# A change to a kernel

A Trainium2 kernel in raw Bass. Each change is traced through the code before it is run; then its result is given, and at the end why.

## The inputs

From the reference program:

~~~python
kernel_name = 'mk_vit_tower_d2_tok_img1024_r4_66972a'
~~~

The reference program's inputs, by name, type and shape:

~~~text
x: float32 [64, 3, 96, 96]
L0_tok_cls_token: float32 [1, 1, 256]
L0_tok_cls_pos_embedding: float32 [1, 1, 256]
L0_tok_ln1_g: float32 [768]
L0_tok_ln1_b: float32 [768]
L0_tok_W: float32 [768, 256]
L0_tok_bias: float32 [256]
L0_tok_ln2_g: float32 [256]
L0_tok_ln2_b: float32 [256]
L0_attn_wq: float32 [256, 256]
L0_attn_bq: float32 [256]
L0_attn_wk: float32 [256, 256]
L0_attn_bk: float32 [256]
L0_attn_wv: float32 [256, 256]
L0_attn_bv: float32 [256]
L0_attn_wp: float32 [256, 256]
L0_attn_bp: float32 [256]
L0_ffn_w1: float32 [1024, 256]
L0_ffn_conv_w: float32 [1024, 1, 3]
L0_ffn_conv_b: float32 [1024]
L0_ffn_w2: float32 [256, 1024]
L1_attn_Wq: float32 [256, 256]
L1_attn_bq: float32 [256]
L1_attn_Wk: float32 [256, 256]
L1_attn_bk: float32 [256]
L1_attn_Wv: float32 [256, 256]
L1_attn_bv: float32 [256]
L1_attn_Wo: float32 [256, 256]
L1_attn_bo: float32 [256]
L1_attn_rel_bias: float32 [257, 16]
L1_ffn_Wr: float32 [256, 16]
L1_ffn_br: float32 [16]
L1_ffn_W1: float32 [16, 256, 512]
L1_ffn_b1: float32 [16, 512]
L1_ffn_W2: float32 [16, 512, 256]
L1_ffn_b2: float32 [16, 256]
~~~

## The kernel

This version passes the check below. Parts that the changes do not touch are left out, as marked.

~~~python
from contextlib import ExitStack
import numpy as np
import concourse.bass as bass
from concourse import mybir
F32 = mybir.dt.float32
BF16 = mybir.dt.bfloat16
U32 = mybir.dt.uint32
I32 = mybir.dt.int32
ALU = mybir.AluOpType
ACT = mybir.ActivationFunctionType
AX = mybir.AxisListType
P = 128
# ... lines 13 to 15 left out
T = NP + 1
D = 256
FP = C * PATCH * PATCH
KF = FP // P
H, DH = 16, 16
QH = 64 // DH
FH = 1024
MH = FH // P
# ... lines 24 to 27 left out
NB = B // NI
CTX = 2
ITERS = NB // CTX
NT = NI * T
# ... lines 32 to 34 left out
NPB = NI * NP
RP = NPB // J
# ... lines 37 to 40 left out
GK = GH * T
PR = 64 + T
# ... lines 43 to 70 left out
def build(nc, d, out):
# ... lines 72 to 77 left out
    with ExitStack() as ctx:
# ... lines 79 to 83 left out
        k.ones = sb("ones", [P, P])
        k.xn = sb("xn", [R, COLS, XW])
        k.logits = sb("logits", [R, COLS, E])
        k.ps = ctx.enter_context(nc.psum_tensor("ps", [P, 8, 512], F32))
        with ExitStack() as tower_ctx:
# ... lines 89 to 103 left out
            k.w1 = sbt("w1", [P, 2, FH], BF16)
# ... lines 105 to 112 left out
def setup_embed(nc, ctx, sem, d, k, h0, xs_d, weighted_d, b1_d, b2_d):
    def sb(name, shape, dt=F32):
        return ctx.enter_context(nc.sbuf_tensor(name, shape, dt))
    wp = sb("wp", [P, KF, D])
    wc = sb("wc", [P, KF, D + 1])
    g1, b1 = sb("g1", [P, KF]), sb("b1", [P, KF])
    mean_w = sb("mean_w", [P, P])
    bias_row = sb("bias_row", [1, D])
    out_bias = sb("out_bias", [RP, D])
    g2, b2, pos = sb("g2", [RP, D]), sb("b2", [RP, D]), sb("pos", [RP, J, D])
# ... lines 123 to 125 left out
    wt = [sb("w1_raw", [P, 2 * FH]), sb("w2_raw", [P, MH * D])]
    wq = [sb("w1_round", [P, 2 * FH]), sb("w2_round", [P, MH * D])]
    wsum, wscale = sb("wsum", [P, 2]), sb("wscale", [P, 2])
# ... lines 129 to 131 left out
    rows = lambda v, n: v.unsqueeze(0).broadcast_to([n, D])
    front_loads = [
        (wp[:, :, :], d.W.rearrange("(k p) n -> p k n", p=P)), (g1[:, :], d.ln1_g), (b1[:, :], d.ln1_b),
        (bias_row[:, :], d.tok_bias.unsqueeze(0))]
    mid_loads = [
        (wt[0][:, :].rearrange("p (k n) -> p k n", k=2), d.w1T.rearrange("(k p) n -> p k n", p=P)),
        (wt[1][:, :].rearrange("p (k n) -> p k n", k=MH), d.w2T.rearrange("(k p) n -> p k n", p=P)),
        (g2[:, :], rows(d.ln2_g, RP)), (b2[:, :], rows(d.ln2_b, RP)), (pos[:, :, :], d.pos),
        (cls[:, :], rows(d.cls, B)), (cls_pos[:, :], rows(d.cls_pos, B)), (eb[0][:, :], d.b1), (eb[1][:, :], d.b2),
        (k.ident[:, :], d.ident), (filler[:, :, :], d.filler)]
    late_loads = [
        (k.rot[:, :], d.rot), (k.cos[:, :], d.cos), (k.sin[:, :], d.sin), (k.head_mask[:, :], d.head_mask),
        (k.value_mask[:, :], d.value_mask), (k.conv[:, :, :], d.conv),
        (k.wr[:, :, :], d.Wr.rearrange("(k p) n -> p k n", p=P)), (k.br[:, :], d.br.unsqueeze(0).broadcast_to([P, E])),
        (k.attn[0].bias[:, :], d.causal)]
    for l in range(2):
        for n in range(4):
            late_loads.append((k.attn[l].w[:, n, :, :], d.attn_w[l][n].rearrange("(k p) n -> p k n", p=P)))
        for dst, src in zip((k.attn[l].qb, k.attn[l].kb, k.attn[l].vb), d.attn_b[l]):
            late_loads.append((dst[:, :], src))
        late_loads.append((k.attn[l].ob[:, :], rows(d.attn_ob[l], P)))
    front_loaded, mid_loaded, late_loaded = sem("front_loaded"), sem("mid_loaded"), sem("late_loaded")
    rel_loaded, filled = sem("rel_loaded"), sem("filled")
    ones_set, zero_set, rel_clear = sem("ones_set"), sem("zero_set"), sem("rel_clear")
    gained, mean_mm, centred, bias_mm = sem("gained"), sem("mean_mm"), sem("centred"), sem("bias_mm")
    pos_done, cls_done, rel_done = sem("pos_done"), sem("cls_done"), sem("rel_done")
    wsum_done, wsum_mm, wq_step = sem("wsum_done"), sem("wsum_mm"), sem("wq_step")
    split, split_out = sem("split"), sem("split_out")
    q_scaled = sem("q_scaled")
    def start_loads(sp):
        for dst, src in front_loads:
            sp.dma_start(dst, src).then_inc(front_loaded, 16)
    def fill_dram(sp):
# ... lines 165 to 170 left out
        sp.dma_start(weighted_d[0:2 * COLS * R, :].rearrange("(a b) n -> a b n", b=J * R)[:, J * R - 1, :],
                     zero[0:2 * NB, :]).then_inc(filled, 16)
        sp.wait_ge(mid_loaded, 16 * len(mid_loads))
        for s in range(2):
            sp.dma_start(xs_d[0:SLOTS, :].rearrange("(a s p) n -> p s a n", s=2, p=P)[:, s, :, :],
                         filler[:, s:s + 1, :].broadcast_to([P, TILES // 2, XW])).then_inc(filled, 16)
        sp.dma_start(xs_d[SLOTS:NROWS, :], filler[:, 0, :]).then_inc(filled, 16)
        sp.wait_ge(cls_done, 1)
        sp.dma_start(h0[0:B * T, :].rearrange("(b t) n -> b t n", t=T)[:, 0, :], cls[:, :]).then_inc(filled, 16)
        for n, dst in enumerate((b1_d, b2_d)):
            for i in range(3):
                sp.wait_ge(split, 5 * n + (1, 3, 5)[i])
                sp.dma_start(dst[i, :].rearrange("(e n) -> e n", e=E), ebp[n][i][:, :]).then_inc(split_out, 16)
    def start_gpsimd(g):
        g.memset(mean_w[:, :], 1.0 / FP).then_inc(ones_set, 1)
        g.memset(k.ones[:, :], 1.0).then_inc(ones_set, 1)
        g.memset(k.half[:, :], -0.5).then_inc(ones_set, 1)
        g.memset(rel_rev[:, :, :], 0.0).then_inc(rel_clear, 1)
        g.memset(zero[:, :], 0.0).then_inc(zero_set, 1)
    def reverse_rel(g):
        g.wait_ge(rel_loaded, 32)
        rr = rel_rev[:, :, :]
        back = bass.AP(rr.tensor, T - 1, [list(rr.ap[0]), [T, H], [-1, T]])
        g.tensor_copy(k.attn[1].bias[:, :].rearrange("p (h t) -> p h t", h=H), back).then_inc(rel_done, 1)
    def start_vector(v):
        v.wait_ge(front_loaded, 16 * len(front_loads))
        for i in range(KF):
            v.tensor_scalar(wc[:, i, 0:D], wp[:, i, :], g1[:, i:i + 1], None, ALU.mult).then_inc(gained, 1)
        v.memset(wc[:, :, D:D + 1], 1.0).then_inc(gained, 1)
        v.wait_ge(mean_mm, 1)
        v.tensor_tensor(wc[:, :, 0:D], wc[:, :, 0:D], k.ps[:, 0, 0:D].unsqueeze(1).broadcast_to([P, KF, D]),
                        ALU.subtract).then_inc(centred, 1)
        v.wait_ge(mid_loaded, 16 * len(mid_loads))
# ... lines 204 to 216 stand in the diff
        v.reciprocal(k.wunit[:, :], wscale[:, :]).then_inc(wq_step, 1)
    def small_vector(v):
        v.tensor_add(cls[:, :], cls[:, :], cls_pos[:, :]).then_inc(cls_done, 1)
        v.tensor_copy(k.ident_bf[:, :], k.ident[:, :]).then_inc(cls_done, 1)
        for n in range(2):
            v.tensor_copy(ebp[n][0][:, :], eb[n][:, :]).then_inc(split, 1)
            v.wait_ge(split, 5 * n + 1)
            v.tensor_tensor(ebr[n][:, :], eb[n][:, :], ebp[n][0][:, :], ALU.subtract).then_inc(split, 1)
            v.wait_ge(split, 5 * n + 2)
            v.tensor_copy(ebp[n][1][:, :], ebr[n][:, :]).then_inc(split, 1)
            v.wait_ge(split, 5 * n + 3)
            v.tensor_tensor(ebr[n][:, :], ebr[n][:, :], ebp[n][1][:, :], ALU.subtract).then_inc(split, 1)
            v.wait_ge(split, 5 * n + 4)
            v.tensor_copy(ebp[n][2][:, :], ebr[n][:, :]).then_inc(split, 1)
    TCOLS = 2 * FH // ITERS
    def ternary(v, it):
        part = bass.ds(it * TCOLS, TCOLS)
        w_done = (k.w1[:, :, :].rearrange("p k n -> p (k n)"), k.w2[:, :, :].rearrange("p k n -> p (k n)"))
        for n in range(2):
            v.tensor_scalar(wq[n][:, part], wt[n][:, part], wscale[:, n:n + 1], MAGIC, ALU.mult, ALU.add)\
                .then_inc(wq_step, 1)
        v.wait_ge(wq_step, it * 6 + 5)
        for n in range(2):
            v.tensor_scalar(wq[n][:, part], wq[n][:, part], MAGIC, -1.0, ALU.subtract, ALU.max).then_inc(wq_step, 1)
        v.wait_ge(wq_step, it * 6 + 7)
        for n in range(2):
            v.tensor_scalar(w_done[n][:, part], wq[n][:, part], 1.0, None, ALU.min).then_inc(wq_step, 1)
    def start_tensor(t):
        t.wait_ge(ones_set, 3)
        t.wait_ge(gained, KF)
        for i in range(KF):
# ... lines 248 to 256 stand in the diff
        c = Bag()
        c.s = s
        c.x = sb(f"x{s}", [P, KF, NPB])
        c.xx = sb(f"xx{s}", [P, KF, NPB])
        c.z = sb(f"z{s}", [RP, J, D])
        c.tok = sb(f"tok{s}", [RP, J, D])
        c.mean, c.var, c.rstd = (sb(f"{n}{s}", [RP, J]) for n in ("e_mean", "e_var", "e_rstd"))
        c.st, c.mv = sb(f"e_st{s}", [RP, J, 6]), sb(f"e_mv{s}", [RP, J, 2])
        c.x_loaded, c.squared, c.prod_mm = sem(f"x_loaded{s}"), sem(f"squared{s}"), sem(f"prod_mm{s}")
        c.norm, c.powers, c.stored = sem(f"e_norm{s}"), sem(f"e_powers{s}"), sem(f"stored{s}")
        c.paired = sem(f"paired{s}")
        c.z_done, c.tok_done = sem(f"z_done{s}"), sem(f"tok_done{s}")
        cs.append(c)
    ps = k.ps
    NORM = 9
    PIECES = 10
    def pieces(j):
        r, end = RP * j, RP * (j + 1)
        while r < end:
            n = min(end, (r // NP + 1) * NP) - r
            yield r - RP * j, n, r // NP, r % NP
            r += n
    with nc.Block() as block:
        @block.sync
        def _(sp):
            def load(c, it):
                sp.dma_start(c.x[:, :, :], d.x[:, bass.ds(it * (CTX * NPB) + c.s * NPB, NPB)]
                             .rearrange("(k p) n -> p k n", p=P)).then_inc(c.x_loaded, 16)
# ... lines 285 to 290 stand in the diff
                    if not last:
                        sp.wait_ge(c.prod_mm, it + 1)
                        load(c, it + 1)
                for c in cs:
                    sp.wait_ge(c.tok_done, it + 1)
                    for j in range(J):
                        for row, n, img, s in pieces(j):
                            sp.dma_start(h0[bass.ds(it * (CTX * NI * T) + ((c.s * NI + img) * T + 1 + s), n), :],
                                         c.tok[row:row + n, j, :]).then_inc(c.stored, 16)
            with sp.Fori(0, ITERS - 1) as it:
                body(it, False)
            body(ITERS - 1, True)
            for c in cs:
                sp.wait_ge(c.stored, 16 * PIECES * ITERS)
            sp.wait_ge(filled, 16 * 6)
# ... lines 306 to 321 stand in the diff
        @block.tensor
        def _(t):
            def products(c, it, first):
                t.wait_ge(c.x_loaded, it * 16 + 16)
                if not first:
                    t.wait_ge(c.z_done, it)
                for j in range(J):
                    for i in range(KF):
                        t.matmul(ps[0:RP, 4 * c.s + j, 0:D + 1], c.x[:, i, RP * j:RP * j + RP], wc[:, i, :],
                                 start=(i == 0), stop=(i == KF - 1))
                t.wait_ge(c.paired, it + 1)
                for j in range(J):
                    for i in range(KF // 2):
                        mm = t.matmul(ps[0:RP, 4 * c.s + 3, j:j + 1], c.xx[:, i, RP * j:RP * j + RP],
                                      k.ones[:, 0:1], start=(i == 0), stop=(i == KF // 2 - 1))
                mm.then_inc(c.prod_mm, 1)
# ... lines 338 to 349 stand in the diff
        @block.gpsimd
        def _(g):
            def pair(c, it, first):
                g.wait_ge(c.squared, it * KF + KF)
                g.tensor_tensor(c.xx[:, 0:KF // 2, :], c.xx[:, 0:KF // 2, :], c.xx[:, KF // 2:KF, :], ALU.add)\
                    .then_inc(c.paired, 1)
            def power(c, it, n):
                g.wait_ge(c.norm, it * NORM + (4, 7)[n])
                g.tensor_tensor(c.rstd[:, :], c.var[:, :], k.half[0:RP, :], ALU.pow).then_inc(c.powers, 1)
            def block_steps(c, it, first, then):
                power(c, it, 0)
                power(c, it, 1)
                then()
                g.wait_ge(c.norm, it * NORM + 9)
                if not first:
                    g.wait_ge(c.stored, it * (16 * PIECES))
                g.tensor_tensor(c.tok[:, :, :], c.z[:, :, :], pos[:, :, :], ALU.add).then_inc(c.tok_done, 1)
            a, b = cs
            start_gpsimd(g)
            pair(a, 0, True)
            g.wait_ge(pos_done, 1)
            block_steps(a, 0, True, lambda: pair(b, 0, True))
            block_steps(b, 0, True, lambda: pair(a, 1, False))
            reverse_rel(g)
            with g.Fori(1, ITERS - 1) as it:
                block_steps(a, it, False, lambda: pair(b, it, False))
                block_steps(b, it, False, lambda: pair(a, it + 1, False))
            last = ITERS - 1
            block_steps(a, last, False, lambda: pair(b, last, False))
            block_steps(b, last, False, lambda: None)
        @block.vector
        def _(v):
            def variance(c, it):
                sums = ps[0:RP, 4 * c.s:4 * c.s + J, D:D + 1].rearrange("p j o -> p (j o)")
                squares = ps[0:RP, 4 * c.s + 3, 0:J]
                v.wait_ge(c.prod_mm, it + 1)
                v.tensor_scalar(c.mean[:, :], sums, 1.0 / FP, None, ALU.mult).then_inc(c.norm, 1)
                v.wait_ge(c.norm, it * NORM + 1)
                v.scalar_tensor_tensor(c.mean[:, :], c.mean[:, :], -1.0, c.mean[:, :], ALU.mult, ALU.mult)\
                    .then_inc(c.norm, 1)
                v.wait_ge(c.norm, it * NORM + 2)
                v.scalar_tensor_tensor(c.var[:, :], squares, 1.0 / FP, c.mean[:, :], ALU.mult, ALU.add)\
                    .then_inc(c.norm, 1)
                v.wait_ge(c.norm, it * NORM + 3)
                v.tensor_scalar(c.var[:, :], c.var[:, :], EPS, None, ALU.add).then_inc(c.norm, 1)
            def project(c, it, first):
                v.wait_ge(c.powers, it * 2 + 1)
                if not first:
                    v.wait_ge(c.tok_done, it)
                for j in range(J):
                    zj = v.scalar_tensor_tensor(c.z[:, j, :], ps[0:RP, 4 * c.s + j, 0:D], c.rstd[:, j:j + 1],
                                                out_bias[:, :], ALU.mult, ALU.add)
                zj.then_inc(c.z_done, 1)
                v.wait_ge(c.z_done, it + 1)
                for j in range(J):
                    st = v.bn_stats(c.st[:, j, :], c.z[:, j, :])
                st.then_inc(c.norm, 1)
                v.wait_ge(c.norm, it * NORM + 5)
                v.nop(nofuse=True)
                for j in range(J):
                    mv = v.bn_aggr(c.mv[:, j, :], c.st[:, j, :])
                mv.then_inc(c.norm, 1)
                v.wait_ge(c.norm, it * NORM + 6)
                v.tensor_scalar(c.var[:, :], c.mv[:, :, 1:2].rearrange("p j o -> p (j o)"), EPS, None, ALU.add)\
                    .then_inc(c.norm, 1)
            def normalise(c, it):
                v.wait_ge(c.powers, it * 2 + 2)
                for j in range(J):
                    zj = v.tensor_scalar(c.z[:, j, :], c.z[:, j, :], c.mv[:, j, 0:1], c.rstd[:, j:j + 1],
                                         ALU.subtract, ALU.mult)
                zj.then_inc(c.norm, 1)
# ... lines 421 to 441 stand in the diff
    SIGNALS = dict(
        h_loaded=16, base_stored=16,
        ln=16,
        ln_power=4, xt_mm=3, xt=3,
        qk_mm=8, q0=4, rope_mm=4, rope_cos=4, rope_sin=4, rope_sum=4, q1=4, keys=4,
        v_mm=4, v_ev=4, vt_mm=8, values=8,
        score_mm=8, biased=8, row_max=8, shifted=8, prob=8, probt_mm=8, probt=8, pv_mm=8, inv_sum=8, y=8,
        yt_mm=8, yt=8, proj_mm=2, h_bias=2, h_attn=2,
        quant=7,
        xq_mm=1, xq=1, unit_mm=1, unit=1, hid_mm=8, hid=8, mid=8, left=8, right=8, silu=8, pad=1,
        hidt_mm=3, quant2=24,
        hq_mm=3, hq=3, out_mm=3, h_ffn=3,
        logit_mm=1, logit=1, xn_kept=1, base=1)
    assert 2 * len(SIGNALS) < 200
    cs = []
    for s in range(CTX):
        c = Bag()
        c.s, c.sem = s, {n: sem(f"{n}_{s}") for n in SIGNALS}
        c.ps = k.ps[:, 4 * s:4 * s + 4, :]
        c.h, c.hb, c.xh, c.qf = (sb(f"{n}{s}", [R, J, D]) for n in ("h", "hb", "xh", "qf"))
        c.h_in = sb(f"h_in{s}", [R, J, D])
        c.base = c.qf
        c.st, c.mv = sb(f"st{s}", [R, J, 6]), sb(f"mv{s}", [R, J, 2])
        c.var, c.rstd = sb(f"var{s}", [R, J]), sb(f"rstd{s}", [R, J])
        c.xt = sb(f"xt{s}", [P, 2, NTP])
        c.qt = sb(f"qt{s}", [P, 2, NT])
        c.v = sb(f"v{s}", [GK, NI, H, DV])
        c.sc2 = sb(f"sc{s}", [P, 2, HT])
        c.mx2, c.rs = sb(f"mx{s}", [P, 2, H]), sb(f"rs{s}", [P, H])
        c.pt = sb(f"pt{s}", [GK, G, PR])
# ... lines 472 to 476 left out
        words = max(4 * NT * 3 + 2 * NI * GK + 2 * NI * QH * T,
                    2 * MH * NTP + FH + FH // 2 + MH * NTP // 2 + NTP + NTP)
# ... lines 479 to 494 left out
        c.qf2 = take(FH)
        c.qb2 = take(FH // 2, dt=BF16)
# ... lines 497 to 499 left out
        cs.append(c)
# ... lines 501 to 503 left out
    img_bc = lambda table: table[:, :].unsqueeze(1).broadcast_to([P, NI, T])
    bft = lambda bank: bank.bitcast(BF16)
    LENGTH = dict(project0=30.0, attend0=38.0, ffn=50.0, project1=26.0, attend1=40.0)
    STAGES = tuple(LENGTH)
    def run(eng, stage):
# ... lines 509 to 524 left out
        first, last = STAGES[0], STAGES[-1]
        together(stages(cs[0], [(n, 0) for n in STAGES]),
                 stages(cs[1], [(n, 0) for n in STAGES[:-1]], LENGTH[first]))
        with eng.Fori(1, ITERS) as it:
            together(stages(cs[0], [(n, it) for n in STAGES]),
                     stages(cs[1], [(last, it - 1)] + [(n, it) for n in STAGES[:-1]]))
        together(stages(cs[1], [(last, ITERS - 1)]))
    PAIR_SPAN = NPAIR + 2.5
    def sync_program(sp):
# ... lines 534 to 541 left out
        a, b = cs
        def body(it, first, last):
            for c in cs:
                if c is b and not first:
                    store(b, it - 1)
                if not last:
                    wait(sp, c, it, "h_bias", 1)
                    load(c, it + 1)
            store(a, it)
        load(a, 0)
        load(b, 0)
        body(0, True, False)
        with sp.Fori(1, ITERS - 1) as it:
            body(it, False, False)
        body(ITERS - 1, False, True)
        store(b, ITERS - 1)
        for c in cs:
            sp.wait_ge(c.sem["base_stored"], 16 * (ITERS + 1))
    def vector_program(v):
        for c in cs:
# ... lines 562 to 584 left out
        def normalise(c, it, n):
            wait(v, c, it, "ln_power", n + 1)
            h = c.h_in if n == 0 else c.h
            for j in range(J):
                xj = v.tensor_scalar(c.xh[:, j, :], h[:, j, :], c.mv[:, j, 0:1], c.rstd[:, j:j + 1],
                                     ALU.subtract, ALU.mult)
            xj.then_inc(c.sem["ln"], 1)
        def rotate(c, it):
            for i in range(4):
                yield 0.42 + 0.04 * i
                wait(v, c, it, "rope_mm", i + 1)
                v.tensor_tensor(c.rn[:, i, :].rearrange(images, i=NI), c.ps[:, i, 0:NT].rearrange(images, i=NI),
                                img_bc(k.sin), ALU.mult).then_inc(c.sem["rope_sin"], 1)
            for i in range(4):
# ... lines 599 to 601 left out
                dst = c.qt[:, i, 0:NT] if i < 2 else c.rn[:, i, :]
                v.tensor_tensor(dst, c.rc[:, i, :], c.rn[:, i, :], ALU.add).then_inc(c.sem["rope_sum"], 1)
        def spread_keys(c, it, l):
            for f in range(2):
                yield 0.69 + 0.04 * f
                wait(v, c, it, *(("rope_sum", 3 + f) if l == 0 else ("q1", 3 + f)))
                for o in range(QH):
                    kd = v.tensor_scalar(c.kd[:, f, :, o, :], c.rn[:, 2 + f, :].rearrange(images, i=NI),
                                         k.head_mask[:, o:o + 1], None, ALU.mult)
                kd.then_inc(c.sem["keys"], 1)
        def values(c, it, l):
            for q in range(4):
                yield 0.8 + 0.05 * q
                wait(v, c, it, "vt_mm", 4 * l + q + 1)
                src = c.ps[0:GK, (q + 2) % 4, :].rearrange("p (i h n) -> p i h n", i=2, h=H)
                for i in range(2):
                    vv = v.tensor_tensor(c.v[:, 2 * q + i, :, 0:DH], src[:, i, :, :],
                                         k.value_mask[:, :].unsqueeze(2).broadcast_to([GK, H, DH]), ALU.mult)
# ... lines 620 to 633 left out
        def divide(c, it, q):
# ... lines 635 to 640 left out
            v.tensor_tensor(c.y[0:PR, :].rearrange("p (h n) -> p h n", h=H), ysum[:, :, 0:DH],
                            c.rs[0:PR, :].unsqueeze(2).broadcast_to([PR, H, DH]), ALU.mult).then_inc(c.sem["y"], 1)
# ... lines 643 to 648 left out
        def quantise_input(c, it):
# ... lines 650 to 660 left out
            v.tensor_scalar(c.am[:, :], c.am[:, :], 127.0, None, ALU.mult).then_inc(c.sem["quant"], 1)
            step(4)
            v.reciprocal(c.unit_in[:, :], c.am[:, :]).then_inc(c.sem["quant"], 1)
            for j in range(J):
                qj = v.tensor_scalar(c.qf[:, j, :], c.xh[:, j, :], c.am[:, j:j + 1], MAGIC, ALU.mult, ALU.add)
# ... lines 666 to 668 left out
        def hidden(c, it, m):
# ... lines 670 to 673 left out
            v.tensor_tensor(c.t0[:, m, 0:NT], c.ps[:, (m + 2) % 4, 0:NT], c.unit[:, 0:NT], ALU.mult)\
                .then_inc(c.sem["hid"], 1)
        def convolve_left(c, it, m):
# ... lines 677 to 679 left out
            v.scalar_tensor_tensor(am[:, :, 1:T], tm[:, :, 0:T - 1], k.conv[:, m, 0:1], am[:, :, 1:T],
                                   ALU.mult, ALU.add).then_inc(c.sem["left"], 1)
        def convolve_right(c, it, m):
# ... lines 683 to 685 left out
            v.scalar_tensor_tensor(am[:, :, 0:T - 1], tm[:, :, 1:T], k.conv[:, m, 2:3], am[:, :, 0:T - 1],
                                   ALU.mult, ALU.add).then_inc(c.sem["right"], 1)
        def quantise_hidden(c, it, j):
            src = c.ps[0:R, 2 * (j % 2):2 * (j % 2) + 2, :].rearrange("p b n -> p (b n)")
# ... lines 690 to 692 left out
            v.tensor_reduce(c.am2[:, :], src, AX.X, ALU.max, apply_absolute_value=True).then_inc(c.sem["quant2"], 1)
# ... lines 694 to 698 left out
            v.tensor_scalar(c.am2[:, :], c.am2[:, :], 127.0, None, ALU.mult).then_inc(c.sem["quant2"], 1)
            step(4)
            v.reciprocal(c.unit2[:, j:j + 1], c.am2[:, :]).then_inc(c.sem["quant2"], 1)
            v.tensor_scalar(c.qf2[0:R, :], src, c.am2[:, :], MAGIC, ALU.mult, ALU.add).then_inc(c.sem["quant2"], 1)
# ... lines 703 to 706 left out
            v.tensor_tensor(c.unit2[:, j:j + 1], c.unit2[:, j:j + 1], k.wunit[0:R, 1:2], ALU.mult)\
                .then_inc(c.sem["quant2"], 1)
        def add_ffn(c, it, j):
            wait(v, c, it, "out_mm", j + 1)
            wait(v, c, it, "quant2", 8 * j + 8)
            v.scalar_tensor_tensor(c.h[:, j, :], c.ps[0:R, 2 * (j % 2) + 1, 0:D], c.unit2[:, j:j + 1], c.h[:, j, :],
                                   ALU.mult, ALU.add).then_inc(c.sem["h_ffn"], 1)
        def stage(name, c, it):
            if name == "ffn":
# ... lines 716 to 718 left out
                normalise(c, it, 1)
# ... lines 720 to 743 left out
            if name.startswith("project"):
# ... lines 745 to 747 left out
                normalise(c, it, 2 * l)
# ... lines 749 to 762 left out
            if l == 1:
                layer_norm(c, it, 3)
                yield (NPAIR + 1.9) / PAIR_SPAN
                normalise(c, it, 3)
                yield 1.0
                wait(v, c, it, "logit_mm", 1)
                v.tensor_tensor(k.logits[:, bass.ds(it * (CTX * J) + c.s * J, J), :],
                                c.ps[0:R, 2, 0:J * E].rearrange("p (j e) -> p j e", j=J),
                                k.br[0:R, :].unsqueeze(1).broadcast_to([R, J, E]), ALU.add).then_inc(c.sem["logit"], 1)
        run(v, stage)
    def gpsimd_program(g):
# ... lines 774 to 776 left out
        def add_bias(c, it, l):
            wait(g, c, it, "ln", 8 * l + 4)
            h = c.h_in if l == 0 else c.h
            g.tensor_tensor(c.hb[:, :, :], h[:, :, :], k.attn[l].ob[0:R, :].unsqueeze(1).broadcast_to([R, J, D]),
                            ALU.add).then_inc(c.sem["h_bias"], 1)
        def rope_cos(c, it):
            for i in range(4):
                yield 0.3 + 0.04 * i
                wait(g, c, it, "q0", i + 1)
                g.tensor_tensor(c.rc[:, i, :].rearrange(images, i=NI), c.qk[:, i, :].rearrange(images, i=NI),
                                img_bc(k.cos), ALU.mult).then_inc(c.sem["rope_cos"], 1)
        def shift(c, it, q):
            wait(g, c, it, "row_max", q + 1)
            s3 = c.sc2[0:PR, q % 2, :].rearrange("p (h t) -> p h t", h=H)
            g.tensor_tensor(s3, s3, c.mx2[0:PR, q % 2, :].unsqueeze(2).broadcast_to([PR, H, T]), ALU.subtract)\
                .then_inc(c.sem["shifted"], 1)
        def stage(name, c, it):
# ... lines 794 to 798 left out
            if name.startswith("project"):
# ... lines 800 to 820 left out
    def scalar_program(a):
# ... lines 822 to 824 left out
        def queries_keys(c, it, l):
            w = k.attn[l]
            for i in range(4):
                yield 0.24 + 0.04 * i
                wait(a, c, it, "qk_mm", 4 * l + i + 1)
                dst = c.qk[:, i, :] if l == 0 else c.qt[:, i, 0:NT] if i < 2 else c.rn[:, i, :]
                bias, scale = (w.qb, DH ** -0.5) if i < 2 else (w.kb, 1.0)
                a.activation(dst, c.ps[:, i, 0:NT], ACT.Identity, bias=bias[:, i % 2:i % 2 + 1], scale=scale)\
                    .then_inc(c.sem["q0" if l == 0 else "q1"], 1)
        def value_rows(c, it, l):
            for f in range(2):
                yield 0.62 + 0.05 * f
                wait(a, c, it, "v_mm", 2 * l + f + 1)
                a.activation(c.vr[:, f, :, :, :],
                             c.ps[:, f, 0:NT].rearrange(images, i=NI).unsqueeze(2).broadcast_to([P, NI, GH, T]),
# ... lines 840 to 843 left out
        def evacuate_prob(c, it, q):
            wait(a, c, it, "probt_mm", q + 1)
            for b, (g, n) in enumerate(((0, 4), (4, 2))):
                src = c.ps[0:GK, 2 + b, 0:n * PR].rearrange("p (g t) -> p g t", g=n)
                pt = a.activation(c.pt[:, g:g + n, 0:PR], src, ACT.Copy)
            pt.then_inc(c.sem["probt"], 1)
        def evacuate_y(c, it, q):
            wait(a, c, it, "yt_mm", q + 1)
            p = q % NPAIR
            src = c.ps[:, 2, 0:2 * P].rearrange("p (f i t) -> p f i t", f=2, i=2)
            dst = c.yt[:, :, 2 * T * p:2 * T * (p + 1)].rearrange("p f (i t) -> p f i t", i=2)
            a.activation(dst, src[:, :, :, 0:T], ACT.Copy).then_inc(c.sem["yt"], 1)
        def ffn(c, it):
            yield 0.13
            wait(a, c, it, "xq_mm", 1)
            src = bft(c.ps[:, 0, :])[:, 0:2 * J * (R + 1)].rearrange("p (f j t) -> p f j t", f=2, j=J)
            a.activation(c.xq[:, :, :].rearrange("p f (j t) -> p f j t", j=J), src[:, :, :, 0:R], ACT.Copy)\
# ... lines 861 to 872 left out
            for j in range(J):
                yield (0.67, 0.77, 0.91)[j]
                wait(a, c, it, "hq_mm", j + 1)
                src = bft(c.ps[:, 2 * (j % 2), :])[:, 0:MH * (R + 1)].rearrange("p (m t) -> p m t", m=MH)
                a.activation(c.hq[:, :, R * j:R * j + R], src[:, :, 0:R], ACT.Copy).then_inc(c.sem["hq"], 1)
        def stage(name, c, it):
# ... lines 879 to 882 left out
            if name.startswith("project"):
# ... lines 884 to 902 left out
    def tensor_program(t):
# ... lines 904 to 909 left out
        def project(c, which, l, f, bank):
            w = k.attn[l].w
            for i in range(2):
                mm = t.matmul(c.ps[:, bank, 0:NT], w[:, which, i, P * f:P * f + P], c.xt[:, i, 0:NT],
                              start=(i == 0), stop=(i == 1))
            return mm
        def queries_keys(c, it, l):
            for i in range(4):
# ... lines 918 to 920 left out
                project(c, i // 2, l, i % 2, i).then_inc(c.sem["qk_mm"], 1)
# ... lines 922 to 927 left out
        def value_products(c, it, l):
            for f in range(2):
                yield 0.56 + 0.05 * f
                wait(t, c, it, *(("rope_sin", f + 1) if l == 0 else ("q1", f + 1)))
                project(c, 2, l, f, f).then_inc(c.sem["v_mm"], 1)
# ... lines 933 to 990 left out
        def output_projection(c, it, l):
            wait(t, c, it, "yt", NPAIR * (l + 1))
            dst = c.ps[0:R, 2:4, :].rearrange("p b n -> p (b n)")
            for j in range(J):
                for f in range(2):
                    mm = t.matmul(dst[:, D * j:D * j + D], c.yt[:, f, R * j:R * j + R], k.attn[l].w[:, 3, f, :],
                                  start=(f == 0), stop=(f == 1))
            mm.then_inc(c.sem["proj_mm"], 1)
        def transpose_hidden(c, it, j):
# ... lines 1000 to 1006 left out
            dst = c.ps[0:R, 2 * (j % 2):2 * (j % 2) + 2, :].rearrange("p b n -> p (b n)")
            for m in range(MH):
                tr = t.transpose(dst[:, P * m:P * m + P], c.a[:, m, R * j:R * j + R], k.ident[:, :])
            tr.then_inc(c.sem["hidt_mm"], 1)
        def ffn(c, it):
            yield 0.12
            wait(t, c, it, "quant", 7)
            dst = bft(c.ps[:, 0, :])
            for j in range(J):
                for f in range(2):
                    o = (R + 1) * (J * f + j)
                    tr = t.transpose(dst[:, o:o + R], c.qb[:, j, P * f:P * f + P], k.ident_bf[0:R, 0:R])
            tr.then_inc(c.sem["xq_mm"], 1)
            for j in range(J):
                mm = t.matmul(c.ps[:, 1, R * j:R * j + R], c.unit_in[:, j:j + 1].broadcast_to([R, P]),
# ... lines 1022 to 1040 left out
            for j in range(J):
                yield (0.66, 0.765, 0.905)[j]
                wait(t, c, it, "quant2", 8 * j + 7)
                dst = bft(c.ps[:, 2 * (j % 2), :])
                for m in range(MH):
                    tr = t.transpose(dst[:, (R + 1) * m:(R + 1) * m + R], c.qb2[0:R, P * m:P * m + P],
# ... lines 1047 to 1057 left out
        def stage(name, c, it):
# ... lines 1059 to 1062 left out
            if name.startswith("project"):
# ... lines 1064 to 1103 left out
def experts(nc, ctx, sem, d, k, base_d, xs_d, weighted_d, b1_d, b2_d, out):
# ... lines 1105 to 1112 left out
    ps = k.ps
    with ExitStack() as dctx:
# ... lines 1115 to 1123 left out
        both = sbd("both", big, BF16)
# ... lines 1125 to 1134 left out
        with nc.Block() as block:
            @block.sync
            def _(sp):
                for dst, src in tables:
                    sp.dma_start(dst, src).then_inc(t_loaded, 16)
                for n, (dst, src) in enumerate(((eb1, b1_d), (eb2, b2_d))):
                    sp.dma_start(dst[:, :, :].rearrange("i e n -> i (e n)"), src).then_inc(eb_loaded, 16)
# ... lines 1142 to 1157 left out
            def _(v):
# ... lines 1159 to 1163 left out
                def over_e(table):
                    return table[:, :].unsqueeze(2).broadcast_to(big)
                def over_c(table):
                    return table[:, :].unsqueeze(1).broadcast_to(big)
# ... lines 1168 to 1172 left out
                did(v.tensor_tensor(pr[:, :, :], pr[:, :, :], over_e(red), ALU.mult))
                v.wait_ge(t_loaded, 16 * len(tables))
                for n, (src, m) in enumerate(((pr, m1), (pr2, m2))):
                    did(v.tensor_reduce(m[:, :], src[:, :, :], AX.X, ALU.max))
                    did(v.tensor_tensor(ta[:, :, :], src[:, :, :], over_e(m), ALU.is_ge))
                    did(v.tensor_tensor(ta[:, :, :], ta[:, :, :], over_c(rank), ALU.mult))
                    did(v.tensor_reduce(top[:, :], ta[:, :, :], AX.X, ALU.max))
                    did(v.tensor_tensor(oh[n][:, :, :], ta[:, :, :], over_e(top), ALU.is_ge))
                    if n == 0:
                        did(v.scalar_tensor_tensor(pr2[:, :, :].rearrange("p c e -> p (c e)"),
                                                   oh[0][:, :, :].rearrange("p c e -> p (c e)"), -2.0,
                                                   pr[:, :, :].rearrange("p c e -> p (c e)"), ALU.mult, ALU.add))
# ... lines 1185 to 1189 left out
                for n in range(2):
                    did(v.tensor_tensor(oh[n][:, :, :], oh[n][:, :, :], over_e(valid), ALU.mult))
# ... lines 1192 to 1197 left out
                src, dst = ta, tb
                s = 1
                while s < COLS:
                    did(v.tensor_copy(dst[:, 0:s, :], src[:, 0:s, :]))
                    did(v.tensor_add(dst[:, s:, :], src[:, s:, :], src[:, 0:COLS - s, :]))
                    src, dst = dst, src
                    s *= 2
                did(v.tensor_scalar(nt[:, :], src[:, COLS - 1, :], 1.0 / P, (P - 1) / P - 0.5 + 0.5 / P,
                                    ALU.mult, ALU.add))
# ... lines 1207 to 1216 left out
                did(v.tensor_tensor(tile_cmp[:, :, :], tile_no[:, :].unsqueeze(2).broadcast_to([1, TILES, E]),
                                    a_[0:1, :].unsqueeze(1).broadcast_to([1, TILES, E]), ALU.is_ge))
# ... lines 1219 to 1222 left out
                did(v.tensor_scalar(b_[:, :], b_[:, :], float(P), None, ALU.mult))
                did(v.tensor_tensor(dst[:, :, :].rearrange("p c e -> p (c e)"),
                                    src[:, :, :].rearrange("p c e -> p (c e)"), ps[0:R, 1, 0:COLS * E], ALU.subtract))
                did(v.tensor_tensor(src[:, :, :].rearrange("p c e -> p (c e)"),
                                    dst[:, :, :].rearrange("p c e -> p (c e)"), ps[0:R, 0, 0:COLS * E], ALU.add))
                did(v.tensor_tensor(src[:, :, :], src[:, :, :], over_c(b_), ALU.add))
                for n in range(2):
                    did(v.tensor_tensor(dst[:, :, :], src[:, :, :], oh[n][:, :, :], ALU.mult))
                    did(v.tensor_reduce(red[:, :], dst[:, :, :], AX.X, ALU.add))
# ... lines 1232 to 1247 left out
    cs = []
    for s in range(2):
# ... lines 1250 to 1259 left out
        c.ps = ps[:, 4 * s:4 * s + 4, :]
        cs.append(c)
# ... lines 1262 to 1264 left out
    with nc.Block() as block:
        @block.sync
        def _(sp):
            def load(c, it):
                sp.dma_start(c.x[:, :], xs_d[bass.ds(it * (2 * P) + c.s * P, P), :]).then_inc(c.x_in, 16)
            for c in cs:
                load(c, 0)
            sp.dma_start(k.xn[:, :, 0:D], base_d.rearrange("c r n -> r c n")).then_inc(base_in, 16)
            with sp.Fori(1, N) as it:
                for c in cs:
# ... lines 1275 to 1281 left out
        def _(g):
            def body(it, first):
                for c in cs:
                    g.wait_ge(c.tag_kept, it + 1)
                    if not first:
                        g.wait_ge(c.o_out, it * 16)
                    g.nop(nofuse=True)
                    g.tensor_copy(c.to[:, :], c.tag[:, 0:1]).then_inc(c.tags, 1)
                    g.tensor_copy(c.weight[:, :], c.tag[:, 1:2]).then_inc(c.tags, 1)
                for c in cs:
                    g.wait_ge(c.tags, it * 2 + 2)
                    g.wait_ge(c.o_ready, it + 1)
                    g.nop(nofuse=True)
                    g.indirect_dma_start(weighted_d, bass.IndirectOffsetOnAxis(ap=c.to[:, 0:1], axis=0),
                                         c.o[:, :], None).then_inc(c.o_out, 16)
            body(0, True)
            with g.Fori(1, N) as it:
                body(it, False)
            for c in cs:
                g.wait_ge(c.o_out, 16 * N)
        @block.tensor
        def _(t):
# ... lines 1304 to 1310 left out
            def body(it, first, last):
                experts_of = []
                for c in cs:
                    e = t.value_load(tile_expert[0:1, bass.ds(it * 2 + c.s, 1)], min_val=0, max_val=E - 1)
                    experts_of.append(e)
                    t.matmul(c.ps[:, 1, :], ones_bf[0:3, :], eb1[:, bass.ds(e, 1), :].rearrange("i o n -> i (o n)"),
                             start=True, stop=False)
                    t.wait_ge(c.xt_ready, it + 1)
                    for f in range(2):
                        mm = t.matmul(c.ps[:, 1, :], c.xt[:, f, :],
                                      ew1[:, bass.ds(e, 1), f, :].rearrange("p o n -> p (o n)"),
                                      start=False, stop=(f == 1))
                    mm.then_inc(c.h_mm, 1)
                for c in cs:
                    if not last:
                        turn_x(c, it + 1)
                    t.wait_ge(c.gelu, it + 1)
                    for f in range(4):
                        tr = t.transpose(c.ps[:, 2, P * f:P * f + P], c.h[:, P * f:P * f + P], k.ident[:, :])
                    tr.then_inc(c.h_turned, 1)
                for c, e in zip(cs, experts_of):
                    if not first:
                        t.wait_ge(c.o_ready, it)
                    t.matmul(c.ps[:, 3, 0:D], ones_bf[0:3, :], eb2[:, bass.ds(e, 1), :].rearrange("i o n -> i (o n)"),
                             start=True, stop=False)
                    t.wait_ge(c.ht_ready, it + 1)
                    for f in range(4):
                        mm = t.matmul(c.ps[:, 3, 0:D], c.ht[:, P * f:P * f + P],
                                      ew2[:, bass.ds(e, 1), f, :].rearrange("p o n -> p (o n)"),
                                      start=False, stop=(f == 3))
                    mm.then_inc(c.o_mm, 1)
            for c in cs:
                turn_x(c, 0)
            body(0, True, False)
            with t.Fori(1, N - 1) as it:
                body(it, False, False)
            body(N - 1, False, True)
        @block.scalar
        def _(a):
            with a.Fori(0, N) as it:
                a.activation(warm[:, bass.ds(it, 1)], k.ones[:, 0:1], ACT.Gelu)
                for c in cs:
# ... lines 1353 to 1355 left out
        def _(v):
            def turned_x(c, it, first):
                v.wait_ge(c.x_turned, it + 1)
                if not first:
                    v.wait_ge(c.h_mm, it)
                v.tensor_copy(c.xt[:, :, :].rearrange("p f n -> p (f n)"), c.ps[:, 0, 0:2 * P]).then_inc(c.xt_ready, 1)
                if not first:
                    v.wait_ge(c.tags, it * 2)
                v.tensor_copy(c.tag[:, :], c.x[:, D:XW]).then_inc(c.tag_kept, 1)
            def body(it, first, last):
                for c in cs:
                    if not last:
                        turned_x(c, it + 1, False)
                    v.wait_ge(c.h_turned, it + 1)
                    v.tensor_copy(c.ht[:, :], c.ps[:, 2, :]).then_inc(c.ht_ready, 1)
                for c in cs:
                    v.wait_ge(c.tags, it * 2 + 2)
                    if not first:
                        v.wait_ge(c.o_out, it * 16)
                    v.wait_ge(c.o_mm, it + 1)
                    v.tensor_scalar(c.o[:, :], c.ps[:, 3, 0:D], c.weight[:, :], None, ALU.mult).then_inc(c.o_ready, 1)
            for c in cs:
                turned_x(c, 0, True)
            body(0, True, False)
            with v.Fori(1, N - 1) as it:
                body(it, False, False)
            body(N - 1, False, True)
# ... lines 1383 to 1420 left out
def shape_constants():
# ... lines 1422 to 1429 left out
    t["pos"] = np.ascontiguousarray(pe[np.arange(NPB) % NP].reshape(J, RP, D).transpose(1, 0, 2))
# ... lines 1431 to 1450 left out
    t["rank"] = np.ascontiguousarray(np.broadcast_to((E - np.arange(E)).astype(f)[None], (R, E)))
    t["upto"] = np.triu(np.ones((R, R), f), 1)
    valid = np.ones((R, COLS), f)
# ... lines 1454 to 1465 left out
def kernel(**inputs):
# ... lines 1467 to 1486 left out
    d.ln1_g, d.ln1_b = give("ln1_g", columns(a["L0_tok_ln1_g"], KF)), give("ln1_b", columns(a["L0_tok_ln1_b"], KF))
    d.W, d.tok_bias = give("W", a["L0_tok_W"]), give("tok_bias", a["L0_tok_bias"])
    d.ln2_g, d.ln2_b = give("ln2_g", a["L0_tok_ln2_g"]), give("ln2_b", a["L0_tok_ln2_b"])
    d.attn_w = [[give(f"L0_{n}", a[f"L0_attn_{n}"].T) for n in ("wq", "wk", "wv", "wp")],
# ... lines 1491 to 1494 left out
    conv = np.concatenate((a["L0_ffn_conv_w"].reshape(FH, 3), a["L0_ffn_conv_b"].reshape(FH, 1)), axis=1)
# ... lines 1496 to 1498 left out
    d.W1, d.b1, d.W2, d.b2 = (give(n, a[f"L1_ffn_{n}"]) for n in ("W1", "b1", "W2", "b2"))
# ... lines 1500 to 1503 left out
~~~

## The check

Each version is built for the chip and then run in the instruction-level simulator with its race detector on. The run must end, and the outputs must be finite and agree with the reference within bounds. A version can fail by a data race, a semaphore race, a deadlock, NaN or inf, wrong values, a read of memory that it has not written, or a refusal by the build. The simulator fills memory that was never written with NaN and refuses most reads of bytes that still belong to an earlier tile.

## Change 1, to the kernel above

~~~diff
--- before.py
+++ after.py
@@ -204,13 +204,14 @@
         for n in range(2):
             v.tensor_reduce(wsum[:, n:n + 1], wt[n][:, :], AX.X, ALU.add, apply_absolute_value=True)\
                 .then_inc(wsum_done, 1)
+        small_vector(v)
         v.wait_ge(bias_mm, 1)
-        v.tensor_copy(out_bias[:, :], k.ps[0:RP, 7, 0:D]).then_inc(centred, 1)
+        v.tensor_copy(out_bias[:, :], k.ps[0:RP, 3, D:2 * D]).then_inc(centred, 1)
         v.tensor_tensor(pos[:, :, :], pos[:, :, :], b2[:, :].unsqueeze(1).broadcast_to([RP, J, D]), ALU.add)\
             .then_inc(pos_done, 1)
     def prepare_ternary(v):
         v.wait_ge(wsum_mm, 1)
-        v.tensor_scalar(wsum[:, :], k.ps[:, 6, 0:2], 1.0 / (D * FH), 1e-5, ALU.mult, ALU.max).then_inc(wq_step, 1)
+        v.tensor_scalar(wsum[:, :], k.ps[:, 3, P:P + 2], 1.0 / (D * FH), 1e-5, ALU.mult, ALU.max).then_inc(wq_step, 1)
         v.wait_ge(wq_step, 1)
         v.reciprocal(wscale[:, :], wsum[:, :]).then_inc(wq_step, 1)
         v.wait_ge(wq_step, 2)
@@ -248,9 +249,9 @@
             mm = t.matmul(k.ps[:, 0, 0:D], mean_w[:, :], wc[:, i, 0:D], start=(i == 0), stop=(i == KF - 1))
         mm.then_inc(mean_mm, 1)
         for i in range(KF):
-            t.matmul(k.ps[0:RP, 7, 0:D], b1[:, i:i + 1].broadcast_to([P, RP]), wp[:, i, :],
+            t.matmul(k.ps[0:RP, 3, D:2 * D], b1[:, i:i + 1].broadcast_to([P, RP]), wp[:, i, :],
                      start=(i == 0), stop=False)
-        t.matmul(k.ps[0:RP, 7, 0:D], k.ones[0:1, 0:RP], bias_row[:, :], start=False, stop=True)\
+        t.matmul(k.ps[0:RP, 3, D:2 * D], k.ones[0:1, 0:RP], bias_row[:, :], start=False, stop=True)\
             .then_inc(bias_mm, 1)
     cs = []
     for s in range(CTX):
@@ -285,6 +286,8 @@
             start_loads(sp)
             for c in cs:
                 load(c, 0)
+            for dst, src in mid_loads:
+                sp.dma_start(dst, src).then_inc(mid_loaded, 16)
             fill_dram(sp)
             def body(it, last):
                 for c in cs:
@@ -306,16 +309,17 @@
             sp.wait_ge(split_out, 16 * 6)
         @block.scalar
         def _(a):
-            a.wait_ge(front_loaded, 16 * len(front_loads))
-            for dst, src in mid_loads:
-                a.dma_start(dst, src).then_inc(mid_loaded, 16)
+            def square(c, it):
+                a.wait_ge(c.x_loaded, it * 16 + 16)
+                for i in range(KF):
+                    a.activation(c.xx[:, i, :], c.x[:, i, :], ACT.Square).then_inc(c.squared, 1)
+            square(cs[0], 0)
             for dst, src in late_loads:
                 a.dma_start(dst, src).then_inc(late_loaded, 16)
-            with a.Fori(0, ITERS) as it:
+            square(cs[1], 0)
+            with a.Fori(1, ITERS) as it:
                 for c in cs:
-                    a.wait_ge(c.x_loaded, it * 16 + 16)
-                    for i in range(KF):
-                        a.activation(c.xx[:, i, :], c.x[:, i, :], ACT.Square).then_inc(c.squared, 1)
+                    square(c, it)
             a.wait_ge(late_loaded, 16 * len(late_loads))
             for l in range(2):
                 a.mul(k.attn[l].qb[:, :], k.attn[l].qb[:, :], DH ** -0.5).then_inc(q_scaled, 1)
@@ -338,12 +342,10 @@
             start_tensor(t)
             t.wait_ge(centred, 1)
             t.wait_ge(gained, KF + 1)
-            products(cs[0], 0, True)
+            for c in cs:
+                products(c, 0, True)
             t.wait_ge(wsum_done, 2)
-            t.matmul(k.ps[:, 6, 0:2], k.ones[:, :], wsum[:, :], start=True, stop=True).then_inc(wsum_mm, 1)
-            t.wait_ge(wq_step, 1)
-            t.wait_ge(centred, 2)
-            products(cs[1], 0, True)
+            t.matmul(k.ps[:, 3, P:P + 2], k.ones[:, :], wsum[:, :], start=True, stop=True).then_inc(wsum_mm, 1)
             with t.Fori(1, ITERS) as it:
                 for c in cs:
                     products(c, it, False)
@@ -421,21 +423,18 @@
                 v.wait_ge(c.norm, it * NORM + 8)
                 v.tensor_tensor(c.z[:, :, :], c.z[:, :, :], g2[:, :].unsqueeze(1).broadcast_to([RP, J, D]), ALU.mult)\
                     .then_inc(c.norm, 1)
-            def body(it, first, between):
+            def body(it, first):
                 for c in cs:
                     variance(c, it)
                     project(c, it, first)
-                    if c.s == 0:
-                        between()
                     normalise(c, it)
-            def prepare():
-                prepare_ternary(v)
-                small_vector(v)
-                ternary(v, 0)
             start_vector(v)
-            body(0, True, prepare)
+            body(0, True)
+            prepare_ternary(v)
+            ternary(v, 0)
             with v.Fori(1, ITERS) as it:
-                body(it, False, lambda: ternary(v, it))
+                body(it, False)
+                ternary(v, it)
 def tower(nc, ctx, sem, k, h0, base_d):
     def sb(name, shape, dt=F32):
         return ctx.enter_context(nc.sbuf_tensor("t_" + name, shape, dt))
~~~

### Trace

1. The diff, hunk by hunk.
- H1: `small_vector(v)` moves into `start_vector` (`cls_done`, `split`). The `out_bias` copy now reads `ps[0:RP, 3, D:2*D]` instead of bank 7. `prepare_ternary` reads `ps[:, 3, P:P+2]` instead of bank 6.
- H2: the bias matmul group writes bank 3, columns 256..511 (`bias_mm`).
- H3: `mid_loads` are issued from SP, before `fill_dram` (`mid_loaded`).
- H4: ScalarE loses the `front_loaded` wait and the mid loads. Trip 0 of `square` is peeled around `late_loads`, and the loop becomes `Fori(1, ITERS)`.
- H5: TensorE runs `products` for both contexts at trip 0, then the wsum matmul into bank 3, columns 128..129. The waits `wq_step >= 1` and `centred >= 2` are removed.
- H6: VectorE runs `body(0)`, then `prepare_ternary`, then `ternary`. In the loop, `ternary` follows `body`.

2. Bank map. `products` writes `ps[0:RP, 4*c.s + j, 0:D+1]` and the squares into `ps[0:RP, 4*c.s + 3, j:j+1]`. The definition of J is left out; the three-entry tuples indexed by `j`, such as `(0.67, 0.77, 0.91)[j]`, give J = 3. Context 0 uses banks 0..2 and bank 3, columns 0..2. Context 1 uses banks 4..6 and bank 7. After the change bank 3 has three users: squares (columns 0..2), wsum (128..129) and bias (256..511). The columns are disjoint, and 512 fp32 columns fit the bank exactly.

3. Is the bias copy ordered after its producer? `v.wait_ge(bias_mm, 1)` stands directly before `v.tensor_copy(out_bias..., k.ps[0:RP, 3, D:2 * D])`, and `bias_mm` rides on the last matmul of the group. That read-after-write is closed.

4. Is the bias copy ordered against the next TensorE write into bank 3? That write is the squares group of context 0, trip 0, `ps[0:RP, 3, j:j+1]`. TensorE's waits before it are:
- `ones_set >= 3` and `gained >= KF` in `start_tensor`.
- `centred >= 1`, raised by the `wc` subtract, which comes before the copy in VectorE's program.
- `gained >= KF + 1`, the `wc` memset, also earlier.
- `c.x_loaded >= 16`, from the SP load.
- `c.paired >= 1`, from `pair(a, 0, True)`, which waits only on `c.squared >= KF`, which waits only on `x_loaded`.

The copy raises `centred` to 2. The only wait on that value, `t.wait_ge(centred, 2)`, is deleted in H5. In the passing kernel it stood before `products(cs[1], 0, True)`, the first later writer of bank 7, where the bias then lived. No chain now runs from the copy to the squares matmuls.

5. Is there an order in the other direction? Before the copy VectorE waits on `front_loaded`, `mean_mm`, `mid_loaded`, `split` and `bias_mm`. The first wait on `c.prod_mm` is in `variance`, after `start_vector` returns. So the VectorE read of bank 3, partitions 0..RP-1, and the TensorE write of bank 3, partitions 0..RP-1, are unordered both ways. They share every quadrant. The Trainium skill, "PSUM — Partial Sum Buffer", states that two engines on one bank and quadrant collide even at disjoint columns, and that guards must go by bank and quadrant, not by address. The timing is also open: the copy follows the mid loads, two 2048-column reductions and `small_vector`, while TensorE needs, beyond the `ones_set`, `gained` and `centred >= 1` waits listed in step 4, only the `x` load, the squares and the pairing. This is an unguarded PSUM bank conflict in the prologue.

6. Does `start=True` on the squares group spoil the bias data? The same PSUM page states that a first matmul clears the written-bits over the bank and leaves the data. The bias group finishes earlier in TensorE's program and no later matmul accumulates onto columns 256..511. The values survive, so this is no second fault. The three squares groups run one after another, each closed before the next starts.

7. The wsum matmul into `ps[:, 3, 128:130]`. It follows `products(cs[1], 0, True)` and `t.wait_ge(wsum_done, 2)`. The read of `wsum` is closed by that wait. VectorE touches bank 3 in `variance(cs[0], 0)`, reading `squares = ps[0:RP, 3, 0:J]` after `prod_mm0 >= 1`. With `first` true, `products(cs[1], 0)` skips the `z_done` wait and waits on `x_loaded1` and `paired1 >= 1`. GpSimd issues `pair(b, 0, True)` as `then()` after `power(a, 0, 1)`, which waits `norm0 >= 7`. The squares read raises `norm0` to 3. So the read is done before `paired1`, which precedes the wsum matmul. The same chain also puts the bias copy ahead of it, through `g.wait_ge(pos_done, 1)` and VectorE's program. This suspicion closes.

8. The wsum read, `k.ps[:, 3, P:P+2]` in `prepare_ternary`. It waits `wsum_mm >= 1`, so the data is written. The next TensorE write to bank 3 is the squares group of context 0, trip 1. Its waits are `x_loaded0 >= 32`, `z_done0 >= 1` and `paired0 >= 2`. `pair(a, 1, False)` is issued after `power(b, 0, 1)`, which waits `norm1 >= 7`. That value is reached inside `project(cs[1], 0)`, before `normalise(cs[1], 0)` and before `prepare_ternary`. The wait `wq_step >= 1` is deleted. TensorE can therefore write columns 0..2 of bank 3 while VectorE reads columns 128..129: a second unordered pair on the same bank, met later than step 5.

9. Semaphore counts and hangs.
- `wq_step`: `prepare_ternary` gives 3. `ternary(0)` adds 2 and waits 5, adds 2 and waits 7, and ends at 9. Trip 1 waits 11 and 13. Trip `it` starts at 6·it + 3, through the last trip. The counts match.
- `wsum_mm` needs `prod_mm1` issued and `wsum_done >= 2`; neither depends on `prepare_ternary`, so no cycle forms.
- `split`: five increments per `n`, waits unchanged. `small_vector` now follows `v.wait_ge(mid_loaded, ...)` in `start_vector`, which covers `cls`, `cls_pos`, `eb` and `k.ident`.
- `mid_loaded`: eleven DMAs, all waits at 176, issued on SP before `fill_dram` waits on them. The first lines of `fill_dram` are left out.
- `squared`: KF per trip per context, trip 0 peeled, trips 1..ITERS-1 in the loop; totals are unchanged.

10. ScalarE overwriting `c.xx` at trip `it`: it waits `x_loaded >= 16·it + 16`, and that load follows `sp.wait_ge(c.prod_mm, it)`, after the last reader of `xx`. The removed `front_loaded` wait only delayed what stood behind it on ScalarE, the DMA issue and the squares; `square` reads nothing from the front loads. The mid loads are fp32 to fp32 for the printed tiles, legal on SP. No space grows.

11. Weighing. No hang, count mismatch or unwritten read appears, and the bytes of the three users of bank 3 are disjoint. What remains is the pair in step 5, the `out_bias` copy against the trip 0 squares matmuls in bank 3, with no semaphore path on any schedule, followed by the like pair in step 8. A detector that went by bytes alone would let both through; the check counts a PSUM bank conflict as a data race. The forecast is a data race on bank 3, first met at step 5.

Verdict before the run: it fails with a data race (chance of passing: 14 in 100).

### Result

The version failed with a data race.

~~~text
PsumBankConflict: PSUM bank conflict (core 0): DVE READ(ps) and the earlier PE WRITE(ps) both use PSUM bank 3, partitions 0-31, and nothing orders them: the earlier instruction is PE instruction #40 and engine DVE is only synchronized with PE instructions through #13.
Prior Instruction I-400 :  PE Matmult out=[dt.float32@ps_set+1538:[[4096, 96], [1, 1]]] in=[dt.float32@ones_set:[[128, 128], [1, 1]], dt.float32@xx0_set+768:[[1728, 128], [1, 96]]] start_tensor_calc=False stop_tensor_calc=True tile_size=(128, 128) tile_position=(0, 0)  update:S[prod_mm0]++1
Current Instruction I-630 : DVE TensorCopy wait:S[bias_mm]>=1 out=[dt.float32@out_bias_set:[[256, 96], [1, 256]]] in=[dt.float32@ps_set+1792:[[4096, 96], [1, 256]]]  update:S[centred]++1
~~~

## Trying a fix

Step 5 found this fault: PE #40 is the last squares matmul (offset 1538, column 2), the DVE copy (I-630) reads 1792, column 256, and #13 carries `bias_mm`. Squares must wait for `centred` 2. Step 8's pair needs `wq_step` 1 before trip 1.

~~~diff
--- before.py
+++ after.py
@@ -335,4 +335,6 @@
                                  start=(i == 0), stop=(i == KF - 1))
                 t.wait_ge(c.paired, it + 1)
+                if first:
+                    t.wait_ge(centred, 2)
                 for j in range(J):
                     for i in range(KF // 2):
@@ -347,4 +349,5 @@
             t.wait_ge(wsum_done, 2)
             t.matmul(k.ps[:, 3, P:P + 2], k.ones[:, :], wsum[:, :], start=True, stop=True).then_inc(wsum_mm, 1)
+            t.wait_ge(wq_step, 1)
             with t.Fori(1, ITERS) as it:
                 for c in cs:
~~~

The bias copy now precedes the first squares write, and the wsum read precedes trip 1. The copy needs only `bias_mm` and earlier work; `prepare_ternary` follows trip 0, which needs no trip 1 matmul, so neither wait forms a cycle. No increment is added, so the counts stand, and space is unchanged. The remaining risk is a fault in the left-out lines or in the reordered loads that the first message hid. Chance of passing: 91 in 100.

The patched version passed the check.

The pass confirms that the two waits together clear the check; the patched version was not run on a chip. No run tested the `centred` wait without `t.wait_ge(wq_step, 1)`, so the need for the second wait rests on the code. The patch cures the conflict and keeps the change's bank layout. It gives up overlap: trip 0 squares wait behind the mid loads, and trip 1 products wait for the `wsum` read, though bank 3 is written only by their squares. Raising `t.wait_ge(centred, 1)` to 2 would hold trip 0 products too.

## Why change 1 failed

The Trainium skill, "PSUM — Partial Sum Buffer", gives the rule: guard by bank and quadrant, even at disjoint columns. In the passing kernel the bias lay in bank 7 and `t.wait_ge(centred, 2)` preceded `products(cs[1], 0, True)`. By that page a chip would raise `PSUM_COLLISION` and likely read a wrong `out_bias` whenever the two overlap in time (not run).

The trace in hindsight. Steps 4 and 5 decided it. Step 2 inferred J = 3 from tuples because the definition is left out; the count to the message's matmul, 6 + 6 + 1 for `start_tensor`, then 18 products and 9 squares, confirms it. Step 11's statement that the check counts a bank conflict as a data race is borne out, since the message objects to disjoint columns of one bank.

Step 8's pair, the `wsum` read against the trip 1 squares, follows from the code but no message shows it: the first run stopped earlier, and the patched version already carried a wait for it.

To carry over. When a change moves a PSUM result into spare columns of a bank already in use, list every TensorE write and every VectorE or ScalarE access of that bank and find a semaphore path between each pair on different engines that shares a quadrant. Disjoint columns give no protection, and each deleted wait should be traced to the bank it guarded.
